# A change to a kernel

A Trainium2 kernel in Tile. Each change is traced through the code before it is run; then its result is given, and at the end why.

## The inputs

The reference program's inputs, by name, type and shape:

~~~text
L0_attn_x: float32 [16, 256, 128]
L0_attn_Wq: float32 [128, 128]
L0_attn_bq: float32 [128]
L0_attn_Wk: float32 [128, 32]
L0_attn_bk: float32 [32]
L0_attn_Wv: float32 [128, 32]
L0_attn_bv: float32 [32]
L0_attn_Wo: float32 [128, 128]
L0_attn_bo: float32 [128]
L0_ffn_gate_w: float32 [8, 128]
L0_ffn_experts_gate_up: float32 [8, 352, 128]
L0_ffn_experts_down: float32 [8, 128, 176]
L0_ffn_shared_gate_w: float32 [352, 128]
L0_ffn_shared_up_w: float32 [352, 128]
L0_ffn_shared_down_w: float32 [128, 352]
L0_ffn_shared_expert_gate_w: float32 [1, 128]
L1_attn_W_DQ: float32 [128, 32]
L1_attn_b_DQ: float32 [32]
L1_attn_W_UQ: float32 [32, 1024]
L1_attn_b_UQ: float32 [1024]
L1_attn_W_DKV: float32 [128, 32]
L1_attn_b_DKV: float32 [32]
L1_attn_W_UK: float32 [32, 1024]
L1_attn_b_UK: float32 [1024]
L1_attn_W_UV: float32 [32, 1024]
L1_attn_b_UV: float32 [1024]
L1_attn_W_QR: float32 [32, 256]
L1_attn_b_QR: float32 [256]
L1_attn_W_KR: float32 [128, 32]
L1_attn_b_KR: float32 [32]
L1_attn_W_O: float32 [1024, 128]
L1_attn_b_O: float32 [128]
L1_ffn_W1: float32 [128, 32]
L1_ffn_b1: float32 [32]
L1_ffn_W2: float32 [32, 8]
L1_ffn_b2: float32 [8]
L1_ffn_Wa: float32 [8, 128, 512]
L1_ffn_Wb: float32 [8, 512, 128]
~~~

## The kernel

This version passes the check below.

~~~python
import math
from contextlib import ExitStack
import concourse.bass as bass
import concourse.tile as tile
from concourse import mybir
from concourse.bass import ts
from concourse.masks import make_identity
from concourse._compat import with_exitstack
F32 = mybir.dt.float32
AF = mybir.ActivationFunctionType
ALU = mybir.AluOpType
AX = mybir.AxisListType
PSUM = bass.MemoryType.PSUM
P = 128
D = 128
SEQ = 256
TB = 512
NB = TB // SEQ
NTT = TB // P
NST = SEQ // P
EPS = 1e-5
E0, I0, SI0, K0 = 8, 176, 352, 2
R0 = E0 * I0 + SI0
NK0 = (R0 + P - 1) // P
H0, G0, J0, HD0 = 16, 4, 4, 8
SCALE0 = HD0 ** 0.5
H1, DK1, DR1, DC1 = 8, 128, 32, 32
NQ1 = DC1 + DR1
SCALE1 = 1.0 / math.sqrt(DK1 + DR1)
Z1, FF1, RH1, K1 = 8, 512, 32, 3
NF1 = FF1 // P
@with_exitstack
def macaron_kernel(ctx: ExitStack, tc: tile.TileContext, a: dict, out: bass.AP):
    nc = tc.nc
    x = a["x"]
    NT = x.shape[0]
    NBLK = NT // TB
    cpool = ctx.enter_context(tc.tile_pool(name="const", bufs=1))
    small = ctx.enter_context(tc.tile_pool(name="small", bufs=3))
    pre = ctx.enter_context(tc.tile_pool(name="pre", bufs=2))
    psa = ctx.enter_context(tc.tile_pool(name="psa", bufs=2, space=PSUM))
    psb = ctx.enter_context(tc.tile_pool(name="psb", bufs=4, space=PSUM))
    def pa(shape):
        return psa.tile(shape, F32, tag="pa", name="pa")
    def pb(shape):
        return psb.tile(shape, F32, tag="pb", name="pb")
    xs = []
    for t in range(NBLK):
        xt = cpool.tile([P, NTT, D], F32, tag=f"x{t}", name=f"x{t}")
        nc.sync.dma_start(xt, x[ts(t, TB), :].rearrange("(i p) f -> p i f", p=P))
        xs.append(xt)
    def load(name, shape=None, start=0):
        src = a[name]
        t = cpool.tile(list(shape or src.shape), F32, tag=name, name=name)
        nc.gpsimd.dma_start(t[start : start + src.shape[0]], src)
        return t
    def load_rows(name):
        src = a[name]
        t = cpool.tile([P, src.shape[0]], F32, tag=name, name=name)
        nc.gpsimd.dma_start(t, src.partition_broadcast(P))
        return t
    ident = cpool.tile([P, P], F32, tag="ident", name="ident")
    make_identity(nc, ident)
    below = cpool.tile([P, E0, E0], F32, tag="below", name="below")
    nc.vector.memset(below, 0.0)
    for i in range(1, E0):
        nc.vector.memset(below[:, i, 0:i], 1.0)
    w_rt = load("w_rt")
    w_gu = cpool.tile([P, 2 * R0], F32, tag="w_gu", name="w_gu")
    for p in range(E0 // 2 + 1):
        cols = slice(p * 4 * I0, (p + 1) * 4 * I0)
        nc.gpsimd.dma_start(w_gu[:, cols], a["w_gu"][:, cols])
    w_dn = load("w_dn")
    w_q0, w_k0, w_v0, w_o0 = load("w_q0"), load("w_k0"), load("w_v0"), load("w_o0")
    b_q0, b_k0 = load("b_q0"), load("b_k0")
    b_v0, b_o0 = load_rows("b_v0"), load_rows("b_o0")
    w_r1, b_r1, w_r2, b_r2 = load("w_r1"), load("b_r1"), load("w_r2"), load_rows("b_r2")
    w_a = cpool.tile([P, Z1, FF1], F32, tag="w_a", name="w_a")
    w_b = cpool.tile([P, Z1, NF1, D], F32, tag="w_b", name="w_b")
    for e in range(Z1):
        nc.gpsimd.dma_start(w_a[:, e], a["w_a"][e])
        nc.gpsimd.dma_start(w_b[:, e], a["w_b"][e].rearrange("(f p) m -> p f m", p=P))
    w_dq, b_dq = load("w_dq"), load("b_dq")
    w_dk, b_dk, b_dv = load("w_dk"), load("b_dk"), load_rows("b_dv")
    mq = cpool.tile([DC1 + 1, H1, NQ1 + 1], F32, tag="mq", name="mq")
    nc.gpsimd.dma_start(mq[:, :, DC1 : 2 * DC1], a["w_qr"])
    w_vo = cpool.tile([P, 2, D], F32, tag="w_vo", name="w_vo")
    b_vo = cpool.tile([P, D], F32, tag="b_vo", name="b_vo")
    cqs, kts, cvs = [], [], []
    for n in range(2):
        cq = cpool.tile([DC1 + 1, TB], F32, tag=f"cq{n}", name=f"cq{n}")
        nc.gpsimd.memset(cq[DC1 : DC1 + 1, :], 1.0)
        cqs.append(cq)
        kt = cpool.tile([NQ1 + 2, TB], F32, tag=f"kt{n}", name=f"kt{n}")
        nc.gpsimd.memset(kt[NQ1 : NQ1 + 2, :], 1.0)
        kts.append(kt)
        cv = cpool.tile([P, NTT, 2, 4, DC1], F32, tag=f"cv{n}", name=f"cv{n}")
        nc.gpsimd.memset(cv, 0.0)
        for v in range(2):
            nc.gpsimd.memset(cv[:, :, v, 2 + v, :], 1.0)
        cvs.append(cv)
    def mla_weights(once):
        def load1(name):
            t = once.tile(list(a[name].shape), F32, tag=name, name=name)
            nc.gpsimd.dma_start(t, a[name])
            return t
        w_uq, w_uk, w_uv = load1("w_uq"), load1("w_uk"), load1("w_uv")
        b_uv, w_o1 = load1("b_uv"), load1("w_o1")
        b_o1 = once.tile([P, D], F32, tag="b_o1", name="b_o1")
        nc.gpsimd.dma_start(b_o1, a["b_o1"].partition_broadcast(P))
        b_uvx = once.tile([P, H1, P], F32, tag="b_uvx", name="b_uvx")
        pm = pb([DC1 + 1, H1, DC1 + 1])
        for h in range(H1):
            nc.tensor.matmul(pm[:, h, :], w_uq[:, h, :], w_uk[:, h, :], start=True, stop=True)
        nc.vector.tensor_copy(mq[:, :, 0:DC1], pm[:, :, 0:DC1])
        nc.vector.tensor_copy(mq[:, :, NQ1 : NQ1 + 1], pm[:, :, DC1 : DC1 + 1])
        pw = pb([P, 2, D])
        for h in range(H1):
            c, e = divmod(h, 2)
            nc.tensor.matmul(
                pw[ts(c, DC1), e, :], w_uv[:, h, :], w_o1[:, h, :], start=True, stop=True
            )
        nc.vector.tensor_copy(w_vo, pw)
        nc.vector.tensor_copy(b_uvx, b_uv.unsqueeze(2).to_broadcast([P, H1, P]))
        pv = pb([P, D])
        for h in range(H1):
            nc.tensor.matmul(
                pv, b_uvx[:, h, :], w_o1[:, h, :], start=(h == 0), stop=(h == H1 - 1)
            )
        nc.vector.tensor_tensor(b_vo, pv, b_o1, ALU.add)
    def transpose4(src, dst):
        pt = pb([P, NTT, P])
        for i in range(NTT):
            nc.tensor.transpose(pt[:, i, :], src[:, i, :], ident)
        nc.vector.tensor_copy(dst, pt.rearrange("p i f -> p (i f)"))
    def layernorm(t):
        xt = xs[t]
        st = small.tile([P, NTT, 6], F32, name="ln_st")
        mv = small.tile([P, NTT, 2], F32, name="ln_mv")
        for i in range(NTT):
            nc.vector.bn_stats(st[:, i, :], xt[:, i, :])
            nc.vector.bn_aggr(mv[:, i, :], st[:, i, :])
        var = small.tile([P, NTT], F32, name="ln_var")
        nc.vector.tensor_scalar(var, mv[:, :, 1], EPS, None, ALU.add)
        sd = small.tile([P, NTT], F32, name="ln_sd")
        nc.scalar.activation(sd, var, AF.Sqrt)
        y = small.tile([P, NTT], F32, name="ln_y")
        nc.vector.reciprocal(y, sd)
        z = small.tile([P, NTT], F32, name="ln_z")
        nc.vector.tensor_tensor(z, y, y, ALU.mult)
        nc.vector.tensor_tensor(z, z, var, ALU.mult)
        nc.vector.tensor_scalar(z, z, -0.5, 1.5, ALU.mult, ALU.add)
        nc.vector.tensor_tensor(y, y, z, ALU.mult)
        xn = pre.tile([P, NTT, D], F32, name="xn")
        for i in range(NTT):
            nc.vector.tensor_scalar(
                xn[:, i, :], xt[:, i, :], mv[:, i, 0:1], y[:, i : i + 1], ALU.subtract, ALU.mult
            )
        xnT = pre.tile([P, TB], F32, name="xnT")
        transpose4(xn, xnT)
        return xnT
    def softmax(dst, logits, n):
        shape = [P, n, E0]
        m = small.tile([P, n], F32, name="sm_m")
        nc.vector.tensor_reduce(m, logits, AX.X, ALU.max)
        ex = small.tile(shape, F32, name="sm_e")
        nc.vector.tensor_tensor(ex, logits, m.unsqueeze(2).to_broadcast(shape), ALU.subtract)
        nc.scalar.activation(ex, ex, AF.Exp)
        s = small.tile([P, n], F32, name="sm_s")
        nc.vector.tensor_reduce(s, ex, AX.X, ALU.add)
        nc.vector.reciprocal(s, s)
        nc.vector.tensor_tensor(dst, ex, s.unsqueeze(2).to_broadcast(shape), ALU.mult)
    def keep_top(dst, s, n, k):
        shape = [P, n, E0, E0]
        s_j = s.unsqueeze(2).to_broadcast(shape)
        s_i = s.unsqueeze(3).to_broadcast(shape)
        eq = small.tile(shape, F32, name="kt_eq")
        nc.vector.tensor_tensor(eq, s_j, s_i, ALU.is_equal)
        nc.vector.tensor_tensor(eq, eq, below.unsqueeze(1).to_broadcast(shape), ALU.mult)
        gt = small.tile(shape, F32, name="kt_gt")
        nc.vector.tensor_tensor(gt, s_j, s_i, ALU.is_gt)
        nc.vector.tensor_tensor(gt, gt, eq, ALU.add)
        rank = small.tile([P, n, E0], F32, name="kt_rank")
        nc.vector.tensor_reduce(rank, gt, AX.X, ALU.add)
        nc.vector.tensor_scalar(rank, rank, float(k), None, ALU.is_lt)
        nc.vector.tensor_tensor(dst, rank, s, ALU.mult)
    def add_half(t, yT):
        py = pb([P, NTT, D])
        for i in range(NTT):
            nc.tensor.transpose(py[:, i, :], yT[:, ts(i, P)], ident)
        nc.vector.scalar_tensor_tensor(
            xs[t].rearrange("p i f -> p (i f)"),
            py.rearrange("p i f -> p (i f)"),
            0.5,
            xs[t].rearrange("p i f -> p (i f)"),
            ALU.mult,
            ALU.add,
        )
    def tick(seqs, phases, n):
        for phase, lag in phases:
            if 0 <= n - lag < len(seqs):
                phase(seqs[n - lag])
    def moe_pre(t):
        xnT = layernorm(t)
        lg = pb([P, NTT, E0 + 1])
        for i in range(NTT):
            nc.tensor.matmul(lg[:, i, :], xnT[:, ts(i, P)], w_rt, start=True, stop=True)
        sc = small.tile([P, NTT, E0], F32, name="moe_sc")
        softmax(sc, lg[:, :, 0:E0], NTT)
        w = small.tile([P, NTT, E0], F32, name="moe_w")
        keep_top(w, sc, NTT, K0)
        ws = small.tile([P, NTT], F32, name="moe_ws")
        nc.vector.tensor_copy(ws, lg[:, :, E0])
        nc.scalar.activation(ws, ws, AF.Exp, scale=-1.0)
        nc.vector.tensor_scalar(ws, ws, 1.0, None, ALU.add)
        nc.vector.reciprocal(ws, ws)
        return xnT, w, ws
    def moe(pool, t, xnT, w, ws):
        hT = pool.tile([P, NK0, TB], F32, name="hT", bufs=2)
        def up(i):
            h = pool.tile([P, R0], F32, name="h", bufs=2)
            lhsT = xnT[:, ts(i, P)]
            for p in range(E0 // 2 + 1):
                ps = pa([P, 2, TB])
                for c in range(2):
                    nc.tensor.matmul(
                        ps[:, c, 0 : 2 * I0],
                        lhsT,
                        w_gu[:, ts(2 * p + c, 2 * I0)],
                        start=True,
                        stop=True,
                    )
                sg = pool.tile([P, 2, I0], F32, name="sg", bufs=3)
                if p < E0 // 2:
                    nc.scalar.activation(sg, ps[:, :, 0:I0], AF.Silu)
                    for c in range(2):
                        e = 2 * p + c
                        nc.vector.scalar_tensor_tensor(
                            h[:, ts(e, I0)],
                            sg[:, c, :],
                            w[:, i, e : e + 1],
                            ps[:, c, I0 : 2 * I0],
                            ALU.mult,
                            ALU.mult,
                        )
                else:
                    sgf = sg.rearrange("p c f -> p (c f)")
                    nc.scalar.activation(sgf, ps[:, 0, 0:SI0], AF.Silu)
                    nc.vector.scalar_tensor_tensor(
                        h[:, E0 * I0 : R0],
                        sgf,
                        ws[:, i : i + 1],
                        ps[:, 1, 0:SI0],
                        ALU.mult,
                        ALU.mult,
                    )
            return h
        def turn(i, h):
            for k0 in range(0, NK0, 4):
                ks = range(k0, min(k0 + 4, NK0))
                pt = pb([P, 4, P])
                for k in ks:
                    n = min(P, R0 - k * P)
                    nc.tensor.transpose(pt[0:n, k - k0, :], h[:, k * P : k * P + n], ident)
                whole = [k for k in ks if (k + 1) * P <= R0]
                dst = hT[:, k0 : k0 + len(whole), ts(i, P)]
                copy = nc.vector.tensor_copy if (k0 // 4) % 2 == 0 else nc.scalar.copy
                copy(dst, pt[:, 0 : len(whole), :])
                for k in ks:
                    if k not in whole:
                        n = R0 - k * P
                        copy(hT[0:n, k, ts(i, P)], pt[0:n, k - k0, :])
        last = None
        for i in range(NTT):
            h = up(i)
            if last is not None:
                turn(*last)
            last = (i, h)
        turn(*last)
        py = pb([P, TB])
        for k in range(NK0):
            n = min(P, R0 - k * P)
            nc.tensor.matmul(
                py, w_dn[0:n, k, :], hT[0:n, k, :], start=(k == 0), stop=(k == NK0 - 1)
            )
        yT = pool.tile([P, TB], F32, name="yT", bufs=2)
        nc.scalar.copy(yT, py)
        add_half(t, yT)
    def gqa_pre(t):
        return (layernorm(t),)
    def gqa(pool, t, xnT):
        xt = xs[t]
        nc.gpsimd.tensor_tensor(
            xt, xt, b_o0.unsqueeze(1).to_broadcast([P, NTT, D]), ALU.add
        )
        qT = pool.tile([P, TB], F32, name="qT", bufs=2)
        pq = pb([P, TB])
        nc.tensor.matmul(pq, w_q0, xnT, start=True, stop=True)
        nc.vector.tensor_scalar(qT, pq, b_q0, 1.0 / SCALE0, ALU.add, ALU.mult)
        kT = pool.tile([P, J0, TB], F32, name="kT", bufs=2)
        for j0 in range(0, J0, 2):
            pk = pa([P, 2, TB])
            for j in range(2):
                nc.tensor.matmul(pk[:, j, :], w_k0[:, j0 + j, :], xnT, start=True, stop=True)
            for j in range(2):
                nc.scalar.activation(
                    kT[:, j0 + j, :], pk[:, j, :], AF.Identity, bias=b_k0[:, j0 + j : j0 + j + 1]
                )
        v = pool.tile([P, NTT, TB], F32, name="v", bufs=2)
        for i in range(NTT):
            pv = pb([P, TB])
            nc.tensor.matmul(pv, xnT[:, ts(i, P)], w_v0, start=True, stop=True)
            nc.vector.tensor_tensor(v[:, i, :], pv, b_v0, ALU.add)
        def weights(b, g, sums):
            rows = slice(32 * g, 32 * g + 32)
            pr = []
            for st in range(NST):
                sc = pa([P, J0, SEQ])
                for j0 in range(0, J0, 2):
                    nc.tensor.matmul(
                        sc[:, j0 : j0 + 2, :],
                        qT[rows, ts(b * NST + st, P)],
                        kT[rows, j0 : j0 + 2, ts(b, SEQ)],
                        start=True,
                        stop=True,
                    )
                nm = small.tile([P, J0], F32, name="nm0", bufs=4)
                nc.vector.tensor_reduce(nm, sc, AX.X, ALU.max, negate=True)
                p = pool.tile([P, J0, SEQ], F32, name="p", bufs=4)
                for j in range(J0):
                    h = g * J0 + j
                    nc.scalar.activation(
                        p[:, j, :],
                        sc[:, j, :],
                        AF.Exp,
                        bias=nm[:, j : j + 1],
                        accum_out=sums[:, st, h : h + 1],
                    )
                pr.append(p)
            return pr
        def values(b, g, pr, po):
            rows = slice(32 * g, 32 * g + 32)
            pT = pool.tile([P, J0 * NST, SEQ], F32, name="pT", bufs=2)
            for st in range(NST):
                for half in range(2):
                    pt = pb([P, 2, NST, P])
                    for j in range(2):
                        for s in range(NST):
                            nc.tensor.transpose(
                                pt[:, j, s, :], pr[st][:, 2 * half + j, ts(s, P)], ident
                            )
                    dst = pT[:, ts(half, 4), ts(st, P)]
                    src = pt.rearrange("p j s q -> p (j s) q")
                    if half == 0:
                        nc.vector.tensor_copy(dst, src)
                    else:
                        nc.scalar.copy(dst, src)
            for n in range(J0 * NST):
                j, s = divmod(n, NST)
                nc.tensor.matmul(
                    po[rows, :],
                    v[:, b * NST + s, g * P + j * 32 : g * P + j * 32 + 32],
                    pT[:, n, :],
                    start=(n == 0),
                    stop=(n == J0 * NST - 1),
                )
        def finish(b, sums, po):
            rs = small.tile([P, NST, H0], F32, name="rs0")
            nc.vector.reciprocal(rs, sums)
            rx = small.tile([P, NST, H0, HD0], F32, name="rx0")
            nc.vector.tensor_copy(rx, rs.unsqueeze(3).to_broadcast([P, NST, H0, HD0]))
            pr = pb([P, NST, P])
            for st in range(NST):
                nc.tensor.transpose(
                    pr[:, st, :], rx[:, st].rearrange("p h d -> p (h d)"), ident
                )
            rT = pool.tile([P, SEQ], F32, name="rT", bufs=2)
            nc.scalar.copy(rT, pr.rearrange("p s q -> p (s q)"))
            oT = pool.tile([P, SEQ], F32, name="oT", bufs=2)
            nc.vector.tensor_tensor(oT, po, rT, ALU.mult)
            py = pb([P, NST, D])
            for st in range(NST):
                nc.tensor.matmul(py[:, st, :], oT[:, ts(st, P)], w_o0, start=True, stop=True)
            dst = xt[:, ts(b, NST), :]
            nc.vector.tensor_tensor(dst, dst, py, ALU.add)
        for b in range(NB):
            sums = small.tile([P, NST, H0], F32, name="sums0")
            po = pb([P, SEQ])
            last = None
            for g in range(G0):
                pr = weights(b, g, sums)
                if last is not None:
                    values(b, *last, po)
                last = (g, pr)
            values(b, *last, po)
            finish(b, sums, po)
    def zones_pre(t):
        xnT = layernorm(t)
        pooled = small.tile([P, NB], F32, name="pooled")
        nc.vector.tensor_reduce(
            pooled, xnT.rearrange("p (b s) -> p b s", b=NB), AX.X, ALU.add
        )
        ph = pb([RH1, NB])
        nc.tensor.matmul(ph, w_r1, pooled, start=True, stop=True)
        hr = small.tile([RH1, NB], F32, name="hr")
        nc.scalar.activation(hr, ph, AF.Tanh, bias=b_r1, scale=1.0 / SEQ)
        hx = small.tile([RH1, NB, P], F32, name="hx")
        nc.vector.tensor_copy(hx, hr.unsqueeze(2).to_broadcast([RH1, NB, P]))
        pl = pb([P, NB, Z1])
        for b in range(NB):
            nc.tensor.matmul(pl[:, b, :], hx[:, b, :], w_r2, start=True, stop=True)
        lg = small.tile([P, NB, Z1], F32, name="zone_lg")
        nc.vector.tensor_tensor(
            lg, pl, b_r2.unsqueeze(1).to_broadcast([P, NB, Z1]), ALU.add
        )
        sc = small.tile([P, NB, Z1], F32, name="zone_sc")
        softmax(sc, lg, NB)
        w = small.tile([P, NB, Z1], F32, name="zone_w")
        keep_top(w, sc, NB, K1)
        tot = small.tile([P, NB], F32, name="zone_tot")
        nc.vector.tensor_reduce(tot, w, AX.X, ALU.add)
        nc.vector.reciprocal(tot, tot)
        nc.vector.tensor_tensor(w, w, tot.unsqueeze(2).to_broadcast([P, NB, Z1]), ALU.mult)
        return xnT, w
    def zones(pool, t, xnT, w):
        acc = xnT
        def up(e):
            hs = []
            for f0 in range(0, NF1, 2):
                ps = pa([P, 2, TB])
                for f in range(2):
                    nc.tensor.matmul(
                        ps[:, f, :], w_a[:, e, ts(f0 + f, P)], xnT, start=True, stop=True
                    )
                h = pool.tile([P, 2, TB], F32, name="zh", bufs=6)
                nc.scalar.activation(h, ps, AF.Gelu_apprx_tanh)
                hs.append(h)
            return hs
        def down(e, hs, acc):
            pz = pb([P, TB])
            for f in range(NF1):
                nc.tensor.matmul(
                    pz, w_b[:, e, f, :], hs[f // 2][:, f % 2, :], start=(f == 0), stop=(f == NF1 - 1)
                )
            new = pool.tile([P, TB], F32, name="acc", bufs=3)
            for b in range(NB):
                nc.vector.scalar_tensor_tensor(
                    new[:, ts(b, SEQ)],
                    pz[:, ts(b, SEQ)],
                    w[:, b, e : e + 1],
                    acc[:, ts(b, SEQ)],
                    ALU.mult,
                    ALU.add,
                )
            return new
        last = None
        for e in range(Z1):
            hs = up(e)
            if last is not None:
                acc = down(*last, acc)
            last = (e, hs)
        acc = down(*last, acc)
        add_half(t, acc)
    def mla_pre(t):
        return (layernorm(t),)
    mla_seqs = []
    def mla(pool, t, xnT):
        xt = xs[t]
        nc.gpsimd.tensor_tensor(
            xt, xt, b_vo.unsqueeze(1).to_broadcast([P, NTT, D]), ALU.add
        )
        cq, kt, cv = cqs[t % 2], kts[t % 2], cvs[t % 2]
        pc = pb([DC1, TB])
        nc.tensor.matmul(pc, w_dq, xnT, start=True, stop=True)
        nc.vector.tensor_scalar(cq[0:DC1, :], pc, b_dq, None, ALU.add)
        pk = pb([NQ1, TB])
        nc.tensor.matmul(pk, w_dk, xnT, start=True, stop=True)
        nc.scalar.activation(kt[0:NQ1, :], pk, AF.Identity, bias=b_dk)
        pv = pb([P, NTT, DC1])
        for i in range(NTT):
            nc.tensor.matmul(
                pv[:, i, :], xnT[:, ts(i, P)], w_dk[:, 0:DC1], start=True, stop=True
            )
        for v in range(2):
            nc.vector.tensor_tensor(
                cv[:, :, v, v, :], pv, b_dv.unsqueeze(1).to_broadcast([P, NTT, DC1]), ALU.add
            )
        qa = pool.tile([NQ1 + 2, H1, TB], F32, name="qa", bufs=2)
        for h in range(H1):
            pq = pb([NQ1 + 1, TB])
            nc.tensor.matmul(pq, mq[:, h, :], cq, start=True, stop=True)
            copy = nc.vector.tensor_copy if h % 2 == 0 else nc.scalar.copy
            copy(qa[0 : NQ1 + 1, h, :], pq)
        def largest(q):
            b = q["b"]
            nm = small.tile([P, NST, H1], F32, name="nm1", bufs=3)
            for st in range(NST):
                for h0 in range(0, H1, 4):
                    sc = pa([P, 4, SEQ])
                    for h in range(4):
                        nc.tensor.matmul(
                            sc[:, h, :],
                            qa[0 : NQ1 + 1, h0 + h, ts(b * NST + st, P)],
                            kt[0 : NQ1 + 1, ts(b, SEQ)],
                            start=True,
                            stop=True,
                        )
                    nc.vector.tensor_reduce(
                        nm[:, st, h0 : h0 + 4], sc, AX.X, ALU.max, negate=True
                    )
            pn = pb([H1, NST, P])
            for st in range(NST):
                nc.tensor.transpose(pn[:, st, :], nm[:, st, :], ident)
            nmT = small.tile([H1, SEQ], F32, name="nmT1", bufs=3)
            nc.vector.tensor_copy(nmT, pn.rearrange("h s q -> h (s q)"))
            nc.sync.dma_start(qa[NQ1 + 1 : NQ1 + 2, :, ts(b, SEQ)], nmT)
        def weights(q):
            b, kt, qa = q["b"], q["kt"], q["qa"]
            pT = q["pool"].tile([P, NST, H1, SEQ], F32, name="pT1", bufs=2)
            for s in range(NST):
                for h0 in range(0, H1, 4):
                    sc = pa([P, 4, SEQ])
                    for h in range(0, 4, 2):
                        nc.tensor.matmul(
                            sc[:, h : h + 2, :],
                            kt[:, ts(b * NST + s, P)],
                            qa[:, h0 + h : h0 + h + 2, ts(b, SEQ)],
                            start=True,
                            stop=True,
                        )
                    nc.scalar.activation(pT[:, s, h0 : h0 + 4, :], sc, AF.Exp, scale=SCALE1)
            q["pT"] = pT
        def values(q):
            b, cv, pT = q["b"], q["cv"], q["pT"]
            oT = q["pool"].tile([P, 2, SEQ], F32, name="oT1", bufs=2)
            for half in range(2):
                po = pb([P, 2, SEQ])
                for n in range(2 * NST):
                    v, s = divmod(n, NST)
                    c = 2 * half + v
                    nc.tensor.matmul(
                        po,
                        cv[:, b * NST + s, v].rearrange("p k f -> p (k f)"),
                        pT[:, s, 2 * c : 2 * c + 2, :],
                        start=(n == 0),
                        stop=(n == 2 * NST - 1),
                    )
                rs = q["pool"].tile([2 * DC1, 2, SEQ], F32, name="rs1", bufs=2)
                nc.vector.reciprocal(rs, po[2 * DC1 : P])
                nc.vector.tensor_tensor(
                    oT[ts(half, 2 * DC1)], po[0 : 2 * DC1], rs, ALU.mult
                )
            q["oT"] = oT
        def project(q):
            oT = q["oT"]
            py = pb([P, NST, D])
            for st in range(NST):
                for e in range(2):
                    nc.tensor.matmul(
                        py[:, st, :],
                        oT[:, e, ts(st, P)],
                        w_vo[:, e, :],
                        start=(e == 0),
                        stop=(e == 1),
                    )
            dst = q["xt"][:, ts(q["b"], NST), :]
            nc.vector.tensor_tensor(dst, dst, py, ALU.add)
        phases = [(largest, 0), (project, 3), (weights, 1), (values, 2)]
        for b in range(NB):
            mla_seqs.append(dict(b=b, kt=kt, qa=qa, cv=cv, xt=xt, pool=pool))
            tick(mla_seqs, phases, len(mla_seqs) - 1)
        if t == NBLK - 1:
            for n in range(3):
                tick(mla_seqs, phases, len(mla_seqs) + n)
    stages = [
        (moe_pre, moe),
        (gqa_pre, gqa),
        (moe_pre, moe),
        (zones_pre, zones),
        (mla_pre, mla),
        (zones_pre, zones),
    ]
    steps = [(s, t) for s in range(len(stages)) for t in range(NBLK)]
    ready = stages[0][0](0)
    pool_ctx = None
    for n, (s, t) in enumerate(steps):
        if t == 0:
            if pool_ctx is not None:
                pool_ctx.__exit__(None, None, None)
            if s == 1:
                with tc.tile_pool(name="once", bufs=1, reuse_waits="tile") as once:
                    mla_weights(once)
            pool_ctx = tc.tile_pool(name=f"stage{s}", bufs=2, reuse_waits="tile")
            pool = pool_ctx.__enter__()
        now = ready
        if n + 1 < len(steps):
            s1, t1 = steps[n + 1]
            ready = stages[s1][0](t1)
        stages[s][1](pool, t, *now)
        if s == len(stages) - 1:
            nc.sync.dma_start(out[ts(t, TB), :].rearrange("(i p) f -> p i f", p=P), xs[t])
    pool_ctx.__exit__(None, None, None)
def _layout(inputs):
    import numpy as np
    g = {k: np.asarray(v) for k, v in inputs.items()}
    f32 = np.float32
    a = {"x": g["L0_attn_x"].reshape(-1, D)}
    gu = g["L0_ffn_experts_gate_up"].reshape(E0 * 2 * I0, D)
    rows = np.concatenate([gu, g["L0_ffn_shared_gate_w"], g["L0_ffn_shared_up_w"]])
    a["w_gu"] = rows.T
    down = np.zeros((NK0 * P, D), f32)
    down[: E0 * I0] = g["L0_ffn_experts_down"].transpose(0, 2, 1).reshape(E0 * I0, D)
    down[E0 * I0 : R0] = g["L0_ffn_shared_down_w"].T
    a["w_dn"] = down.reshape(NK0, P, D).transpose(1, 0, 2)
    a["w_rt"] = np.concatenate([g["L0_ffn_gate_w"], g["L0_ffn_shared_expert_gate_w"]]).T
    a["w_q0"] = g["L0_attn_Wq"]
    a["b_q0"] = g["L0_attn_bq"].reshape(P, 1)
    wk = g["L0_attn_Wk"].reshape(D, G0, HD0)
    bk = g["L0_attn_bk"].reshape(G0, HD0)
    wv = g["L0_attn_Wv"].reshape(D, G0, HD0)
    bv = g["L0_attn_bv"].reshape(G0, HD0)
    k_w = np.zeros((D, J0, G0, J0, HD0), f32)
    k_b = np.zeros((G0, J0, HD0, J0), f32)
    v_w = np.zeros((D, G0, J0, J0, HD0), f32)
    v_b = np.zeros((G0, J0, J0, HD0), f32)
    for j in range(J0):
        k_w[:, j, :, j] = wk
        k_b[:, j, :, j] = bk
        v_w[:, :, j, j] = wv
        v_b[:, j, j] = bv
    a["w_k0"] = k_w.reshape(D, J0, P)
    a["b_k0"] = k_b.reshape(P, J0)
    a["w_v0"] = v_w.reshape(D, TB)
    a["b_v0"] = v_b.reshape(TB)
    a["w_o0"] = g["L0_attn_Wo"].reshape(J0, G0, HD0, D).transpose(1, 0, 2, 3).reshape(P, D)
    a["b_o0"] = g["L0_attn_bo"]
    a["w_r1"] = g["L1_ffn_W1"]
    a["b_r1"] = g["L1_ffn_b1"].reshape(RH1, 1)
    a["w_r2"] = g["L1_ffn_W2"]
    a["b_r2"] = g["L1_ffn_b2"]
    a["w_a"] = g["L1_ffn_Wa"]
    a["w_b"] = g["L1_ffn_Wb"]
    def heads(w, b):
        w = np.concatenate([w, b[None]])
        return w.reshape(-1, H1, DK1).transpose(2, 1, 0)
    a["w_dq"] = g["L1_attn_W_DQ"]
    a["b_dq"] = g["L1_attn_b_DQ"].reshape(DC1, 1)
    a["w_dk"] = np.concatenate([g["L1_attn_W_DKV"], g["L1_attn_W_KR"]], axis=1)
    a["b_dk"] = np.concatenate([g["L1_attn_b_DKV"], g["L1_attn_b_KR"]]).reshape(NQ1, 1)
    a["b_dv"] = g["L1_attn_b_DKV"]
    a["w_uq"] = heads(g["L1_attn_W_UQ"], g["L1_attn_b_UQ"])
    a["w_uk"] = heads(g["L1_attn_W_UK"], g["L1_attn_b_UK"])
    qr = np.concatenate([g["L1_attn_W_QR"], g["L1_attn_b_QR"][None]])
    a["w_qr"] = qr.reshape(DC1 + 1, H1, DR1)
    a["w_uv"] = g["L1_attn_W_UV"].reshape(DC1, H1, DK1).transpose(2, 1, 0)
    a["b_uv"] = g["L1_attn_b_UV"].reshape(H1, DK1).T
    a["w_o1"] = g["L1_attn_W_O"].reshape(H1, DK1, D).transpose(1, 0, 2)
    a["b_o1"] = g["L1_attn_b_O"]
    return {k: np.ascontiguousarray(v) for k, v in a.items()}
def kernel(**inputs):
    import concourse.bacc as _bacc
    from concourse.bass_utils import run_bass_kernel_spmd as _run
    shape = inputs["L0_attn_x"].shape
    nc = _bacc.Bacc("TRN2", target_bir_lowering=False, num_devices=1)
    arrays, args = {}, {}
    for name, arr in _layout(inputs).items():
        arrays[f"in_{name}_dram"] = arr
        args[name] = nc.dram_tensor(
            f"in_{name}_dram", arr.shape, mybir.dt.from_np(arr.dtype), kind="ExternalInput"
        ).ap()
    n = math.prod(shape[:-1])
    out = nc.dram_tensor("out_0_dram", (n, shape[-1]), F32, kind="ExternalOutput").ap()
    with tile.TileContext(nc) as tc:
        macaron_kernel(tc, args, out)
    r = _run(nc, [arrays], core_ids=[0])
    return r.results[0]["out_0_dram"].reshape(shape)
~~~

## The check

Each version is built for the chip and then run in the instruction-level simulator with its race detector on. The run must end, and the outputs must be finite and agree with the reference within bounds. A version can fail by a data race, a semaphore race, a deadlock, NaN or inf, wrong values, a read of memory that it has not written, or a refusal by the build. The simulator fills memory that was never written with NaN and refuses most reads of bytes that still belong to an earlier tile. Tile gives a tile its slot at its first write; tiles of one tag take their slots in the order in which the code first writes them, while other ready work may be reordered; a deadlock over slots is found when the kernel is built.

## Change 1, to the kernel above

~~~diff
--- before.py
+++ after.py
@@ -3,10 +3,11 @@
 import concourse.bass as bass
 import concourse.tile as tile
 from concourse import mybir
-from concourse.bass import ts
+from concourse.bass import ds, ts
 from concourse.masks import make_identity
 from concourse._compat import with_exitstack
 F32 = mybir.dt.float32
+I32 = mybir.dt.int32
 AF = mybir.ActivationFunctionType
 ALU = mybir.AluOpType
 AX = mybir.AxisListType
@@ -38,6 +39,7 @@
     cpool = ctx.enter_context(tc.tile_pool(name="const", bufs=1))
     small = ctx.enter_context(tc.tile_pool(name="small", bufs=3))
     pre = ctx.enter_context(tc.tile_pool(name="pre", bufs=2))
+    wpool = ctx.enter_context(tc.tile_pool(name="zonew", bufs=9))
     psa = ctx.enter_context(tc.tile_pool(name="psa", bufs=2, space=PSUM))
     psb = ctx.enter_context(tc.tile_pool(name="psb", bufs=4, space=PSUM))
     def pa(shape):
@@ -75,30 +77,22 @@
     b_q0, b_k0 = load("b_q0"), load("b_k0")
     b_v0, b_o0 = load_rows("b_v0"), load_rows("b_o0")
     w_r1, b_r1, w_r2, b_r2 = load("w_r1"), load("b_r1"), load("w_r2"), load_rows("b_r2")
-    w_a = cpool.tile([P, Z1, FF1], F32, tag="w_a", name="w_a")
-    w_b = cpool.tile([P, Z1, NF1, D], F32, tag="w_b", name="w_b")
+    iota8 = cpool.tile([P, K1, Z1], F32, tag="iota8", name="iota8")
+    ranks = cpool.tile([P, K1, Z1], F32, tag="ranks", name="ranks")
     for e in range(Z1):
-        nc.gpsimd.dma_start(w_a[:, e], a["w_a"][e])
-        nc.gpsimd.dma_start(w_b[:, e], a["w_b"][e].rearrange("(f p) m -> p f m", p=P))
+        nc.vector.memset(iota8[:, :, e], float(e))
+    for k in range(K1):
+        nc.vector.memset(ranks[:, k, :], float(k))
     w_dq, b_dq = load("w_dq"), load("b_dq")
     w_dk, b_dk, b_dv = load("w_dk"), load("b_dk"), load_rows("b_dv")
-    mq = cpool.tile([DC1 + 1, H1, NQ1 + 1], F32, tag="mq", name="mq")
+    mq = cpool.tile([P, 2, NQ1 + 1], F32, tag="mq", name="mq")
     nc.gpsimd.dma_start(mq[:, :, DC1 : 2 * DC1], a["w_qr"])
+    b_mq = cpool.tile([NQ1 + 1, H1], F32, tag="b_mq", name="b_mq")
+    nc.gpsimd.dma_start(b_mq[DC1 : 2 * DC1], a["b_qr"])
     w_vo = cpool.tile([P, 2, D], F32, tag="w_vo", name="w_vo")
     b_vo = cpool.tile([P, D], F32, tag="b_vo", name="b_vo")
-    cqs, kts, cvs = [], [], []
-    for n in range(2):
-        cq = cpool.tile([DC1 + 1, TB], F32, tag=f"cq{n}", name=f"cq{n}")
-        nc.gpsimd.memset(cq[DC1 : DC1 + 1, :], 1.0)
-        cqs.append(cq)
-        kt = cpool.tile([NQ1 + 2, TB], F32, tag=f"kt{n}", name=f"kt{n}")
-        nc.gpsimd.memset(kt[NQ1 : NQ1 + 2, :], 1.0)
-        kts.append(kt)
-        cv = cpool.tile([P, NTT, 2, 4, DC1], F32, tag=f"cv{n}", name=f"cv{n}")
-        nc.gpsimd.memset(cv, 0.0)
-        for v in range(2):
-            nc.gpsimd.memset(cv[:, :, v, 2 + v, :], 1.0)
-        cvs.append(cv)
+    ones = cpool.tile([P, DC1], F32, tag="ones", name="ones")
+    nc.gpsimd.memset(ones, 1.0)
     def mla_weights(once):
         def load1(name):
             t = once.tile(list(a[name].shape), F32, tag=name, name=name)
@@ -109,11 +103,28 @@
         b_o1 = once.tile([P, D], F32, tag="b_o1", name="b_o1")
         nc.gpsimd.dma_start(b_o1, a["b_o1"].partition_broadcast(P))
         b_uvx = once.tile([P, H1, P], F32, tag="b_uvx", name="b_uvx")
-        pm = pb([DC1 + 1, H1, DC1 + 1])
+        pm = pb([P, 2, DC1 + 1])
         for h in range(H1):
-            nc.tensor.matmul(pm[:, h, :], w_uq[:, h, :], w_uk[:, h, :], start=True, stop=True)
+            nc.tensor.matmul(
+                pm[ts(h % 4, DC1), h // 4, :],
+                w_uq[:, h, 0:DC1],
+                w_uk[:, h, :],
+                start=True,
+                stop=True,
+            )
         nc.vector.tensor_copy(mq[:, :, 0:DC1], pm[:, :, 0:DC1])
         nc.vector.tensor_copy(mq[:, :, NQ1 : NQ1 + 1], pm[:, :, DC1 : DC1 + 1])
+        pm = pb([DC1 + 1, H1])
+        for h in range(H1):
+            nc.tensor.matmul(
+                pm[:, h : h + 1],
+                w_uk[:, h, :],
+                w_uq[:, h, DC1 : DC1 + 1],
+                start=True,
+                stop=True,
+            )
+        nc.vector.tensor_copy(b_mq[0:DC1], pm[0:DC1])
+        nc.vector.tensor_copy(b_mq[NQ1 : NQ1 + 1], pm[DC1 : DC1 + 1])
         pw = pb([P, 2, D])
         for h in range(H1):
             c, e = divmod(h, 2)
@@ -170,7 +181,7 @@
         nc.vector.tensor_reduce(s, ex, AX.X, ALU.add)
         nc.vector.reciprocal(s, s)
         nc.vector.tensor_tensor(dst, ex, s.unsqueeze(2).to_broadcast(shape), ALU.mult)
-    def keep_top(dst, s, n, k):
+    def rank_of(s, n):
         shape = [P, n, E0, E0]
         s_j = s.unsqueeze(2).to_broadcast(shape)
         s_i = s.unsqueeze(3).to_broadcast(shape)
@@ -182,6 +193,9 @@
         nc.vector.tensor_tensor(gt, gt, eq, ALU.add)
         rank = small.tile([P, n, E0], F32, name="kt_rank")
         nc.vector.tensor_reduce(rank, gt, AX.X, ALU.add)
+        return rank
+    def keep_top(dst, s, n, k):
+        rank = rank_of(s, n)
         nc.vector.tensor_scalar(rank, rank, float(k), None, ALU.is_lt)
         nc.vector.tensor_tensor(dst, rank, s, ALU.mult)
     def add_half(t, yT):
@@ -415,82 +429,126 @@
         )
         sc = small.tile([P, NB, Z1], F32, name="zone_sc")
         softmax(sc, lg, NB)
-        w = small.tile([P, NB, Z1], F32, name="zone_w")
-        keep_top(w, sc, NB, K1)
+        rank = rank_of(sc, NB)
+        w = small.tile([P, NB, K1], F32, name="zone_w")
+        zi = small.tile([P, NB, K1], F32, name="zone_zi")
+        shape = [P, K1, Z1]
+        for b in range(NB):
+            eq = small.tile(shape, F32, name="zone_eq")
+            nc.vector.tensor_tensor(
+                eq, rank[:, b, :].unsqueeze(1).to_broadcast(shape), ranks, ALU.is_equal
+            )
+            pick = small.tile(shape, F32, name="zone_pick")
+            nc.vector.tensor_tensor(pick, eq, iota8, ALU.mult)
+            nc.vector.tensor_reduce(zi[:, b, :], pick, AX.X, ALU.add)
+            nc.vector.tensor_tensor(
+                pick, eq, sc[:, b, :].unsqueeze(1).to_broadcast(shape), ALU.mult
+            )
+            nc.vector.tensor_reduce(w[:, b, :], pick, AX.X, ALU.add)
+        number = small.tile([P, NB, K1], I32, name="zone_no")
+        nc.vector.tensor_copy(number, zi)
+        mats = []
+        for b in range(NB):
+            for k in range(K1):
+                e = nc.sync.value_load(number[0:1, b, k : k + 1], min_val=0, max_val=Z1 - 1)
+                m = wpool.tile([P, 2, FF1], F32, name="zone_m")
+                nc.sync.dma_start(m, a["w_z"][ds(e, 1)].rearrange("o p c f -> p (o c) f"))
+                mats.append(m)
         tot = small.tile([P, NB], F32, name="zone_tot")
         nc.vector.tensor_reduce(tot, w, AX.X, ALU.add)
         nc.vector.reciprocal(tot, tot)
-        nc.vector.tensor_tensor(w, w, tot.unsqueeze(2).to_broadcast([P, NB, Z1]), ALU.mult)
-        return xnT, w
-    def zones(pool, t, xnT, w):
-        acc = xnT
-        def up(e):
-            hs = []
-            for f0 in range(0, NF1, 2):
-                ps = pa([P, 2, TB])
-                for f in range(2):
-                    nc.tensor.matmul(
-                        ps[:, f, :], w_a[:, e, ts(f0 + f, P)], xnT, start=True, stop=True
-                    )
-                h = pool.tile([P, 2, TB], F32, name="zh", bufs=6)
-                nc.scalar.activation(h, ps, AF.Gelu_apprx_tanh)
-                hs.append(h)
-            return hs
-        def down(e, hs, acc):
-            pz = pb([P, TB])
+        nc.vector.tensor_tensor(w, w, tot.unsqueeze(2).to_broadcast([P, NB, K1]), ALU.mult)
+        return xnT, w, mats
+    def zones(pool, t, xnT, w, mats):
+        res = pool.tile([P, TB], F32, name="zres", bufs=2)
+        acc = {b: xnT[:, ts(b, SEQ)] for b in range(NB)}
+        def up(b, k):
+            ps = pa([P, NF1, SEQ])
             for f in range(NF1):
                 nc.tensor.matmul(
-                    pz, w_b[:, e, f, :], hs[f // 2][:, f % 2, :], start=(f == 0), stop=(f == NF1 - 1)
+                    ps[:, f, :],
+                    mats[b * K1 + k][:, 0, ts(f, P)],
+                    xnT[:, ts(b, SEQ)],
+                    start=True,
+                    stop=True,
                 )
-            new = pool.tile([P, TB], F32, name="acc", bufs=3)
-            for b in range(NB):
-                nc.vector.scalar_tensor_tensor(
-                    new[:, ts(b, SEQ)],
-                    pz[:, ts(b, SEQ)],
-                    w[:, b, e : e + 1],
-                    acc[:, ts(b, SEQ)],
-                    ALU.mult,
-                    ALU.add,
+            h = pool.tile([P, NF1, SEQ], F32, name="zh", bufs=4)
+            nc.scalar.activation(h, ps, AF.Gelu_apprx_tanh)
+            return h
+        def down(b, k, h):
+            pz = pb([P, SEQ])
+            for f in range(NF1):
+                nc.tensor.matmul(
+                    pz,
+                    mats[b * K1 + k][:, 1, ts(f, P)],
+                    h[:, f, :],
+                    start=(f == 0),
+                    stop=(f == NF1 - 1),
                 )
-            return new
+            if k == K1 - 1:
+                new = res[:, ts(b, SEQ)]
+            else:
+                new = pool.tile([P, SEQ], F32, name="acc", bufs=4)
+            nc.vector.scalar_tensor_tensor(
+                new, pz, w[:, b, k : k + 1], acc[b], ALU.mult, ALU.add
+            )
+            acc[b] = new
         last = None
-        for e in range(Z1):
-            hs = up(e)
-            if last is not None:
-                acc = down(*last, acc)
-            last = (e, hs)
-        acc = down(*last, acc)
-        add_half(t, acc)
+        for b in range(NB):
+            for k in range(K1):
+                h = up(b, k)
+                if last is not None:
+                    down(*last)
+                last = (b, k, h)
+        down(*last)
+        add_half(t, res)
     def mla_pre(t):
         return (layernorm(t),)
     mla_seqs = []
+    mla_tiles = []
     def mla(pool, t, xnT):
         xt = xs[t]
         nc.gpsimd.tensor_tensor(
             xt, xt, b_vo.unsqueeze(1).to_broadcast([P, NTT, D]), ALU.add
         )
-        cq, kt, cv = cqs[t % 2], kts[t % 2], cvs[t % 2]
-        pc = pb([DC1, TB])
+        if t < 2:
+            qa = pool.tile([P, H1, TB], F32, tag=f"qa{t}", name=f"qa{t}", bufs=1)
+            (nc.vector, nc.gpsimd)[t].memset(qa[NQ1:P], 0.0)
+            kt = pool.tile([P, TB], F32, tag=f"kt{t}", name=f"kt{t}", bufs=1)
+            nc.vector.memset(kt[NQ1:P], 0.0)
+            nc.vector.memset(kt[NQ1 : NQ1 + 2], 1.0)
+            mla_tiles.append((qa, kt))
+        qa, kt = mla_tiles[t % 2]
+        cq = pool.tile([P, TB], F32, name="cq", bufs=2)
+        pc = pb([P, TB])
         nc.tensor.matmul(pc, w_dq, xnT, start=True, stop=True)
-        nc.vector.tensor_scalar(cq[0:DC1, :], pc, b_dq, None, ALU.add)
+        nc.vector.tensor_scalar(cq, pc, b_dq, None, ALU.add)
         pk = pb([NQ1, TB])
         nc.tensor.matmul(pk, w_dk, xnT, start=True, stop=True)
         nc.scalar.activation(kt[0:NQ1, :], pk, AF.Identity, bias=b_dk)
+        cv = pool.tile([P, NTT, DC1], F32, name="cv", bufs=2)
         pv = pb([P, NTT, DC1])
         for i in range(NTT):
             nc.tensor.matmul(
                 pv[:, i, :], xnT[:, ts(i, P)], w_dk[:, 0:DC1], start=True, stop=True
             )
-        for v in range(2):
-            nc.vector.tensor_tensor(
-                cv[:, :, v, v, :], pv, b_dv.unsqueeze(1).to_broadcast([P, NTT, DC1]), ALU.add
-            )
-        qa = pool.tile([NQ1 + 2, H1, TB], F32, name="qa", bufs=2)
-        for h in range(H1):
-            pq = pb([NQ1 + 1, TB])
-            nc.tensor.matmul(pq, mq[:, h, :], cq, start=True, stop=True)
-            copy = nc.vector.tensor_copy if h % 2 == 0 else nc.scalar.copy
-            copy(qa[0 : NQ1 + 1, h, :], pq)
+        nc.vector.tensor_tensor(
+            cv, pv, b_dv.unsqueeze(1).to_broadcast([P, NTT, DC1]), ALU.add
+        )
+        for half in range(2):
+            pq = [pa([NQ1 + 1, 2, TB]) for _ in range(2)]
+            for r in range(4):
+                rows = ts(r, DC1)
+                nc.tensor.matmul(
+                    pq[r // 2][:, r % 2, :], mq[rows, half, :], cq[rows, :], start=True, stop=True
+                )
+            for r in range(4):
+                h = 4 * half + r
+                src, bias = pq[r // 2][:, r % 2, :], b_mq[:, h : h + 1]
+                if r % 2 == 0:
+                    nc.vector.tensor_scalar(qa[0 : NQ1 + 1, h, :], src, bias, None, ALU.add)
+                else:
+                    nc.scalar.activation(qa[0 : NQ1 + 1, h, :], src, AF.Identity, bias=bias)
         def largest(q):
             b = q["b"]
             nm = small.tile([P, NST, H1], F32, name="nm1", bufs=3)
@@ -500,8 +558,8 @@
                     for h in range(4):
                         nc.tensor.matmul(
                             sc[:, h, :],
-                            qa[0 : NQ1 + 1, h0 + h, ts(b * NST + st, P)],
-                            kt[0 : NQ1 + 1, ts(b, SEQ)],
+                            qa[:, h0 + h, ts(b * NST + st, P)],
+                            kt[:, ts(b, SEQ)],
                             start=True,
                             stop=True,
                         )
@@ -532,24 +590,21 @@
             q["pT"] = pT
         def values(q):
             b, cv, pT = q["b"], q["cv"], q["pT"]
+            po, ps = pb([P, 2, SEQ]), pb([P, 2, SEQ])
+            for s in range(NST):
+                for to, w in ((po, cv[:, b * NST + s, :]), (ps, ones)):
+                    for c in range(4):
+                        nc.tensor.matmul(
+                            to[ts(c, DC1)],
+                            w,
+                            pT[:, s, 2 * c : 2 * c + 2, :],
+                            start=(s == 0),
+                            stop=(s == NST - 1),
+                        )
+            rs = q["pool"].tile([P, 2, SEQ], F32, name="rs1", bufs=2)
+            nc.vector.reciprocal(rs, ps)
             oT = q["pool"].tile([P, 2, SEQ], F32, name="oT1", bufs=2)
-            for half in range(2):
-                po = pb([P, 2, SEQ])
-                for n in range(2 * NST):
-                    v, s = divmod(n, NST)
-                    c = 2 * half + v
-                    nc.tensor.matmul(
-                        po,
-                        cv[:, b * NST + s, v].rearrange("p k f -> p (k f)"),
-                        pT[:, s, 2 * c : 2 * c + 2, :],
-                        start=(n == 0),
-                        stop=(n == 2 * NST - 1),
-                    )
-                rs = q["pool"].tile([2 * DC1, 2, SEQ], F32, name="rs1", bufs=2)
-                nc.vector.reciprocal(rs, po[2 * DC1 : P])
-                nc.vector.tensor_tensor(
-                    oT[ts(half, 2 * DC1)], po[0 : 2 * DC1], rs, ALU.mult
-                )
+            nc.vector.tensor_tensor(oT, po, rs, ALU.mult)
             q["oT"] = oT
         def project(q):
             oT = q["oT"]
@@ -638,20 +693,21 @@
     a["b_r1"] = g["L1_ffn_b1"].reshape(RH1, 1)
     a["w_r2"] = g["L1_ffn_W2"]
     a["b_r2"] = g["L1_ffn_b2"]
-    a["w_a"] = g["L1_ffn_Wa"]
-    a["w_b"] = g["L1_ffn_Wb"]
+    wb = g["L1_ffn_Wb"].reshape(Z1, NF1, P, D).transpose(0, 2, 1, 3).reshape(Z1, P, FF1)
+    a["w_z"] = np.stack([g["L1_ffn_Wa"], wb], axis=2)
     def heads(w, b):
         w = np.concatenate([w, b[None]])
         return w.reshape(-1, H1, DK1).transpose(2, 1, 0)
-    a["w_dq"] = g["L1_attn_W_DQ"]
-    a["b_dq"] = g["L1_attn_b_DQ"].reshape(DC1, 1)
+    a["w_dq"] = np.tile(g["L1_attn_W_DQ"], (1, 4))
+    a["b_dq"] = np.tile(g["L1_attn_b_DQ"], 4).reshape(P, 1)
     a["w_dk"] = np.concatenate([g["L1_attn_W_DKV"], g["L1_attn_W_KR"]], axis=1)
     a["b_dk"] = np.concatenate([g["L1_attn_b_DKV"], g["L1_attn_b_KR"]]).reshape(NQ1, 1)
     a["b_dv"] = g["L1_attn_b_DKV"]
     a["w_uq"] = heads(g["L1_attn_W_UQ"], g["L1_attn_b_UQ"])
     a["w_uk"] = heads(g["L1_attn_W_UK"], g["L1_attn_b_UK"])
-    qr = np.concatenate([g["L1_attn_W_QR"], g["L1_attn_b_QR"][None]])
-    a["w_qr"] = qr.reshape(DC1 + 1, H1, DR1)
+    qr = g["L1_attn_W_QR"].reshape(DC1, 2, 4, DR1)
+    a["w_qr"] = qr.transpose(2, 0, 1, 3).reshape(P, 2, DR1)
+    a["b_qr"] = g["L1_attn_b_QR"].reshape(H1, DR1).T
     a["w_uv"] = g["L1_attn_W_UV"].reshape(DC1, H1, DK1).transpose(2, 1, 0)
     a["b_uv"] = g["L1_attn_b_UV"].reshape(H1, DK1).T
     a["w_o1"] = g["L1_attn_W_O"].reshape(H1, DK1, D).transpose(1, 0, 2)
~~~

### Trace

1. The diff in order.
   - Imports add `ds` and `I32`. `wpool` "zonew" has bufs=9.
   - `w_a`/`w_b` are dropped; `iota8` and `ranks` are added.
   - `mq` becomes [128,2,65]; `b_mq` [65,8] and `ones` [128,32] are new. The constant `cq`, `kt`, `cv` are dropped.
   - `mla_weights` has `pm` [128,2,33] and a second `pm` [33,8].
   - `keep_top` is split into `rank_of`.
   - `zones_pre` picks three experts per sequence, loads indices on sync and fetches `zone_m`.
   - `zones` loops over (b,k) with `zres`, `zh`, `acc`.
   - `mla` makes `qa0/1` and `kt0/1` in the stage pool, `cq` four times over 128 rows, `cv` [128,4,32], and two `pa` tiles per half.
   - `largest` reads all 128 rows. `values` uses `po`, `ps` by 32-partition outputs.
   - `_layout` changes `w_z`, `w_dq`, `b_dq`, `w_qr`, `b_qr`.

2. Space. Constants lose 32 KiB (`w_a`, `w_b`), 4 KiB (`cq`), 4 KiB (`kt`), 8 KiB (`cv`) and about 1.5 KiB of `mq`. `zonew` adds 9 × 4096 = 36 KiB. Persistent net is about -13 KiB. The mla stage gains kt 4, cq 4 and cv 1 KiB, while its two qa tiles remain 32 KiB. It reaches about 81 KiB against moe's roughly 79.7 KiB, so the peak falls. PSUM is 2 × 2 banks + 4 banks = 8, as before.

3. Expert layout. `wb` is [8,128,512] with column f*128+m. Stacking on axis 2 gives [8,128,2,512]. `a["w_z"][ds(e, 1)].rearrange("o p c f -> p (o c) f")` gives [128,2,512], matching `m`; `o` has size 1, so the merge has one real dimension. In `up`, `[:, 0, ts(f, P)]` is Wa's block; in `down`, `[:, 1, ts(f, P)]` has FF rows on partitions. Both match the old operands.

4. Selection. For b=0, `rank[:, 0, :]` is broadcast to [128,3,8] and compared with `ranks` 0,1,2. `below` breaks ties, so ranks are a permutation and each row has one match. `pick` sums to the expert number, at most 7, and then to its score. Conversion to int32 is exact. The total over three scores equals the old total over the kept ones. Could partition 0 choose differently from others? `hx` replicates one column for all 128 outputs, so all rows hold the same sums. `iota8` and `ranks` are fully written by 8 and 3 memsets.

5. Do nine slots deadlock? Block t takes mats 1-6. `zones_pre(t+1)` precedes `zones(t)` in code: mats 7-9 take free slots, and mat 10 waits for mat 1, used by `up(0,0)` and `down(0,0)` of t. Those need mats 1-6, already issued earlier on sync, plus `xnT` and `w` of t. They need pa/pb slots; `zones_pre(t+1)`'s pb tiles are released by vector and scalar readers, none of which needs a mat. The `tot` lines need only `w`. Mats 11 and 12 wait for 2 and 3 likewise. Next block: mats 13-15 wait for 4-6, mats 16-18 for 7-9, all consumed in order. The output DMA of t waits on zones(t) and no mat depends on it. No cycle. Stage 5's first six are requested during the last mla step, when stage 3's mats have been consumed.

6. Register reads. `number` is written by vector and read by sync's `value_load`; the dependency is on a tracked tile, and the following DMA uses the value on the same engine. Bounds 0..7 keep `ds(e,1)` within eight experts.

7. `zones` accumulation. k=0 reads the `xnT` slice and writes an acc; k=1 reads it; k=2 writes `res[:, ts(b,256)]`. Both halves of `res` are written before `add_half`. At most four acc tiles per block occupy four slots. Each `ps` quarter is 256 columns, two in a bank, each a complete start/stop group, so clearing bits harms no open sum. `zh` has four slots and only two are live.

8. Combined MLA weights. `pm[ts(h % 4, 32), h // 4]` gets W_UQ_h·W_UK_h for h=0 at rows 0-31, h=3 at 96-127, h=7 at rows 96-127 second column block. `w_qr` is reshaped (32,2,4,32) and transposed to row 32r+c, half, agreeing with h=4*half+r. `mq` columns 0:32, 32:64 and 64 are all written. The second `pm` puts the query bias against W_UK in rows 0-31 and against b_UK in row 32; these go to `b_mq` rows 0-31 and 64, and the DMA fills 32-63. All 65 rows are covered, and starts 0, 32, 64 are quadrant starts.

9. Row tiles. r=0 and 1 write the two banks of `pq[0]`, r=2 and 3 the two banks of `pq[1]`: [65,2,512] fp32 has one 2 KiB bank per r. The Trainium skill's page on PSUM says different row tiles may not write one bank at once; here each has its own. Half 1 reuses slots only after the vector and scalar reads of half 0. `cq` rows 32r hold the same latent, since `w_dq` and `b_dq` are tiled four times.

10. Full-K reads. Who writes `qa` and `kt` rows 65-127? For t<2 `qa[64:128]` is zeroed, `kt[64:128]` is zeroed and then rows 64, 65 set to 1. Row 64 of `qa` is overwritten with its product. Rows 66-127 remain 0 × 0. All bytes are finite.

11. Row 65 needs care: `largest` formerly stopped at row 64. For t=0,1, columns of block b still hold 0 in row 65, because the DMA for b writes only `ts(b, SEQ)` after the reads. For t≥2 the row holds the old negated maximum m. Then the scores are s+m and the new value is -(max s)-m. `weights` uses s-max s-m: a shift constant over keys for one query and head. The numerator and `ps` carry the same exp factor, which cancels. The factor is exp(-SCALE1·m), SCALE1 about 0.079; overflow would need raw maxima near 1100, or an alternating sum of that size, which layer-normed input does not suggest. This closes on the softmax ratio, with small rounding.

12. Reuse of `qa[t%2]`. At t=2, seqs 0 and 1 belonged to t=0; `weights` of seq 1 ran at tick 2, within t=1. Values of seq 1 at tick 3 read `cv` of t=0, also within t=1. The rewrite at t=2 comes later and is tracked.

13. `values`. For s=0, c=0..3 open groups in four quadrants of each bank, and s=1 adds. The PSUM page makes the clearing per bank × quadrant, so interleaved c groups do not clear each other. `po` and `ps` are separate banks, two of four pb slots. Row 32c+f, column e is head 2c+e, matching `w_vo`. `ones` makes all 32 rows of `ps` equal the sum. One PSUM input feeds the final multiply.

14. Forecast: no fault is met. The riskiest new access is row 65 in `largest`, closed by the zeroing for t<2 and by the cancelling shift afterwards; next is the nine-slot weight pool, closed by mats 1-6 being consumed independently of mats 10-12.

Verdict before the run: it passes the check (chance of passing: 77 in 100).

### Result

The version produced NaN or inf.

~~~text
NonfiniteError: dt.float32@pa_12041_set:[[1024, 128], [1, 1024]]_acted has 39452 nonfinite elements, 30.0994873046875%
~~~

## Trying a fix

The message reports 39452 nonfinite values, about 30.1 per cent, in a 128 by 1024 activation result named after a `pa` tile. The shape fits the `AF.Exp` in `weights` of `mla`; that assignment is likely, since the message names no line. `qa0` and `qa1` are zeroed only for `t < 2`. From t=2, row 65 holds the value m that `nmT` left two blocks earlier, and the new `qa[:, h0 + h, ...]` and `kt[:, ts(b, SEQ)]` in `largest` add it through the 1 in `kt` row 65. The DMA then stores -(max s) - m, so `weights` takes exp(SCALE1 * (s - max s - m)). With m = -max of the older block, large raw scores overflow before any ratio can cancel. A repair must keep row 65 out of the maximum. Slicing both operands to rows 0-64 does so without another write.

~~~diff
--- before.py
+++ after.py
@@ -559,6 +559,6 @@
                         nc.tensor.matmul(
                             sc[:, h, :],
-                            qa[:, h0 + h, ts(b * NST + st, P)],
-                            kt[:, ts(b, SEQ)],
+                            qa[0 : NQ1 + 1, h0 + h, ts(b * NST + st, P)],
+                            kt[0 : NQ1 + 1, ts(b, SEQ)],
                             start=True,
                             stop=True,
~~~

`largest` now sums only rows 0-64, so its maximum is the true one and each exponent in `weights` is at most about zero. `weights` still reads all 128 rows, with the fresh maximum in row 65 and zeros in 66-127. No tile or byte is added. The remaining risk is a fault behind this one, in the row tiles, the combined `mq` or the expert choice, or a different source for the unnamed activation. Chance of passing: 86 in 100.

The patched version passed the check.

The run confirms that keeping row 65 out of `largest` removes the nonfinite values; the patched version was not run on a chip. The patch cures the fault and gives up only the full-row operands there. Clearing `qa[NQ1 : NQ1 + 2]` before each block's products would keep them (untested). "m = -max of the older block" holds at t=2 and 3; any later m would be an alternating sum.

## Why change 1 failed

The rule is arithmetic from the code: subtracting the maximum keeps every exponent at or below about zero, whatever the scores are, only if the stored value is the negated maximum of the scores without that value itself. A leftover shift cancels in the ratio only while the numerator and the sum stay finite and nonzero. With SCALE1 at 0.079, fp32 can overflow once max(s0) passes about 1122.

The passing kernel's slices `0 : NQ1 + 1` in `largest` kept it so. A chip would lose the same bound (not run): where the exponential becomes infinite, `oT` takes 0·inf.

The trace in hindsight. Step 11 went wrong. It derived the factor exp(-SCALE1·m) rightly, then closed with "which layer-normed input does not suggest". No printed line bounds the raw scores: `qa` and `kt` come from weight products, and `SCALE1` is applied only inside the exponential. Putting the values of t=0 into t=2 leaves +max(s0) in the exponent, so the bound at zero that the subtraction gives is gone.

Step 14 repeats the closure as "the cancelling shift".

Step 2 has a unit slip: the moe stage pool is 57344+14080+4224+4096 = 79744 bytes, 77.9 KiB, not 79.7 KiB. Its conclusion that the peak falls still holds. No second fault showed in the run of the patched version.

To carry over. When a change widens the operand of a softmax max search to a row that stores the previous maximum, check who resets that row on every reuse. A shift that cancels in the ratio is safe only if the code or a known range of the inputs bounds the exponent, so that the numerator and the sum stay finite and the sum stays above zero.
